# A change to a kernel

A Trainium2 kernel in Tile for eight cores. Each change is traced through the code before it is run; then its result is given, and at the end why.

## The inputs

From the reference program:

~~~python
kernel_name = 'mk_seq_postln_d1_jaxref_r8_c66989'
~~~

The reference program's inputs, by name, type and shape, before any split over the cores:

~~~text
L0_attn_x: bfloat16 [2, 1024, 128]
L0_attn_qkv_w: bfloat16 [384, 128]
L0_attn_qkv_b: bfloat16 [384]
L0_attn_out_w: bfloat16 [128, 128]
L0_attn_out_b: bfloat16 [128]
L0_ffn_ln1_weight: bfloat16 [128]
L0_ffn_ln1_bias: bfloat16 [128]
L0_ffn_ln2_weight: bfloat16 [128]
L0_ffn_ln2_bias: bfloat16 [128]
L0_ffn_qkv_weight: bfloat16 [256, 128]
L0_ffn_proj_weight: bfloat16 [128, 128]
L0_ffn_router_weight: bfloat16 [128, 8]
L0_ffn_moe_w1: bfloat16 [8, 128, 512]
L0_ffn_moe_w2: bfloat16 [8, 512, 128]
~~~

## The kernel

This version passes the check below.

~~~python
import numpy as np
import ml_dtypes
import concourse.bass as bass
import concourse.tile as tile
from concourse import mybir
from concourse.kernels.custom_comms.mesh import tile_mesh_allgather_device
F32 = mybir.dt.float32
BF16 = mybir.dt.bfloat16
ACTF = mybir.ActivationFunctionType
OP = mybir.AluOpType
AX = mybir.AxisListType
GROUPS = [list(range(8))]
EPS = 1e-5
CAP = 640.0
def input_shard_spec():
    return {}
def _slots(c):
    pair = (c & 4) | ((c & 2) ^ 2)
    quad = (c & 4) ^ 4
    return [c, c ^ 1, pair, pair + 1, quad, quad + 1, quad + 2, quad + 3]
def _tables():
    bf = ml_dtypes.bfloat16
    slopes = 0.5 ** np.arange(16, dtype=np.float64)
    idx = np.arange(128)
    eye = np.eye(128)
    upper = (idx[:, None] < idx[None, :]).astype(np.float64)
    center = eye - 1.0 / 128.0
    head = ((idx[:, None] // 8) == np.arange(16)[None, :]).astype(np.float64)
    first = np.concatenate([eye, head], axis=1).astype(bf)
    sq = np.concatenate([upper, np.ones((128, 128)), center], axis=1).astype(bf)
    dec = np.exp(-slopes[None, :, None] * np.abs(idx[:, None, None] - idx[None, None, :]))
    dec = dec.reshape(128, 2048).astype(bf)
    fq = np.stack([np.exp(-slopes[None, :] * (128 - idx[:, None])), np.exp(-slopes[None, :] * idx[:, None]), np.ones((128, 16))], axis=2)
    stat = fq.reshape(128, 48).astype(np.float32)
    per = np.zeros((8, 128, 224 + 8), np.float32)
    for c in range(8):
        f = np.zeros((128, 7, 16, 2))
        for t, j in enumerate(_slots(c)[1:]):
            if j > c:
                f[:, t, :, 0] = np.exp(-slopes[None, :] * (128 * (j - c - 1) + idx[:, None]))
            else:
                f[:, t, :, 1] = np.exp(-slopes[None, :] * (128 * (c - j) - idx[:, None]))
        per[c, :, :224] = f.reshape(128, 224)
        per[c, :, 224:232] = (np.arange(8) < c).astype(np.float32)
    return first, sq, dec, stat, per
def kernel(tc, ins, outs):
    nc = tc.nc
    out = outs[0]
    ins = {k: v[:] for k, v in ins.items()}
    x = ins["L0_attn_x"]
    first_np, sq_np, dec_np, stat_np, per_np = _tables()
    first_d = nc.inline_tensor(first_np, name="tab_first")
    sq_d = nc.inline_tensor(sq_np, name="tab_sq")
    dec_d = nc.inline_tensor(dec_np, name="tab_dec")
    stat_d = nc.inline_tensor(stat_np, name="tab_stat")
    per_d = nc.inline_tensor(per_np, name="tab_per")
    pid = nc.sync.partition_id()
    PE, ACT, DVE, POOL = (mybir.EngineType.PE, mybir.EngineType.Activation, mybir.EngineType.DVE, mybir.EngineType.Pool)
    with (
        nc.allow_non_contiguous_dma("small vectors"),
        nc.allow_low_precision("bf16 matmul operands"),
        tc.sbuf_pool(name="const", bufs=1) as cp,
        tc.sbuf_pool(name="work", bufs=2) as wp,
        tc.sbuf_pool(name="probs", bufs=4) as pp,
        tc.psum_pool(name="ps_s", bufs=2) as ps_s,
        tc.psum_pool(name="ps_a", bufs=2) as ps_a,
        tc.psum_pool(name="ps_m", bufs=2) as ps_m,
    ):
        def ct(shape, dt, name):
            return cp.tile(shape, dt, name=name)
        def wt(shape, dt, name):
            return wp.tile(shape, dt, name=name, tag=name)
        def mt(shape, dt, name):
            return ps_m.tile(shape, dt, name=name, tag="m")
        first = ct([128, 144], BF16, "first")
        nc.scalar.dma_start(out=first[:], in_=first_d[:])
        ident, head = first[:, 0:128], first[:, 128:144]
        qw_n = ct([128, 3, 128], BF16, "qw_n")
        nc.scalar.dma_start(out=qw_n[:], in_=ins["L0_attn_qkv_w"].rearrange("(a p) d -> p a d", p=128))
        qbr = ct([1, 16, 3, 8], BF16, "qbr")
        nc.scalar.dma_start(out=qbr[:].rearrange("p h e d -> p (h e d)"), in_=ins["L0_attn_qkv_b"].unsqueeze(0))
        sq = ct([128, 384], BF16, "sq")
        nc.scalar.dma_start(out=sq[:], in_=sq_d[:])
        upper, ones, center = (sq[:, i * 128:(i + 1) * 128] for i in range(3))
        c2 = (pid & 4) + 2 - (pid & 2)
        c4 = 4 - (pid & 4)
        c1 = (pid & 6) + 1 - (pid & 1)
        xo_n = [ct([128, 128], BF16, f"xo_n{b}") for b in range(2)]
        nc.sync.dma_start(out=xo_n[0][:], in_=x[0, bass.ds(pid * 128, 128), :])
        xn1 = ct([128, 2, 128], BF16, "xn1")
        nc.sync.dma_start(out=xn1[:], in_=x[:, bass.ds(c1 * 128, 128), :].rearrange("b p d -> p b d"))
        xn2 = [ct([128, 2, 128], BF16, f"xn2{b}") for b in range(2)]
        xn4 = [ct([128, 4, 128], BF16, f"xn4{b}") for b in range(2)]
        per = ct([128, 232], F32, "per")
        dec = ct([128, 2, 1024], BF16, "dec")
        for b in range(2):
            nc.sync.dma_start(out=xn2[b][:], in_=x[b, bass.ds(c2 * 128, 256), :].rearrange("(n p) d -> p n d", p=128))
            if b == 0:
                nc.sync.dma_start(out=per[:], in_=per_d[bass.ds(pid, 1)].rearrange("o p f -> (o p) f"))
                nc.sync.dma_start(out=dec[:].rearrange("p a f -> p (a f)"), in_=dec_d[:])
            nc.sync.dma_start(out=xn4[b][:], in_=x[b, bass.ds(c4 * 128, 512), :].rearrange("(n p) d -> p n d", p=128))
            if b == 0:
                nc.sync.dma_start(out=xo_n[1][:], in_=x[1, bass.ds(pid * 128, 128), :])
        stat = ct([128, 48], F32, "stat")
        nc.sync.dma_start(out=stat[:], in_=stat_d[:])
        rows = ct([4, 128], BF16, "rows")
        for r, nm in enumerate(["L0_ffn_ln1_weight", "L0_ffn_ln1_bias", "L0_ffn_ln2_weight", "L0_ffn_ln2_bias"]):
            nc.sync.dma_start(out=rows[r:r + 1, :], in_=ins[nm].unsqueeze(0))
        orow = ct([1, 128], BF16, "orow")
        nc.sync.dma_start(out=orow[:], in_=ins["L0_attn_out_b"].unsqueeze(0))
        ow_n = ct([128, 128], BF16, "ow_n")
        nc.sync.dma_start(out=ow_n[:], in_=ins["L0_attn_out_w"])
        w2_n = ct([128, 2, 128], BF16, "w2_n")
        nc.sync.dma_start(out=w2_n[:], in_=ins["L0_ffn_qkv_weight"].rearrange("(a p) d -> p a d", p=128))
        pw_n = ct([128, 128], BF16, "pw_n")
        nc.sync.dma_start(out=pw_n[:], in_=ins["L0_ffn_proj_weight"])
        rw_b = ct([128, 8], BF16, "rw_b")
        nc.sync.dma_start(out=rw_b[:], in_=ins["L0_ffn_router_weight"])
        m1 = ct([128, 8, 512], BF16, "m1")
        nc.sync.dma_start(out=m1[:], in_=ins["L0_ffn_moe_w1"].rearrange("e d f -> d e f"))
        m2 = ct([128, 8, 4, 128], BF16, "m2")
        nc.sync.dma_start(out=m2[:], in_=ins["L0_ffn_moe_w2"].rearrange("e (c p) d -> p e c d", p=128))
        fq = stat[:].rearrange("p (h s) -> p h s", s=3)
        ftab = per[:, 0:224].rearrange("p (t h s) -> p t h s", t=7, h=16)
        before = per[:, 224:232]
        xTo = [ct([128, 128], BF16, f"xTo{b}") for b in range(2)]
        xTg = [{1: ct([128, 1, 128], BF16, f"xTa{b}"), 2: ct([128, 2, 128], BF16, f"xTb{b}"), 4: ct([128, 4, 128], BF16, f"xTc{b}")} for b in range(2)]
        kTg = [{0: ct([128, 1, 128], BF16, f"kTo{b}"), 1: ct([128, 1, 128], BF16, f"kTa{b}"), 2: ct([128, 2, 128], BF16, f"kTb{b}"), 4: ct([128, 4, 128], BF16, f"kTc{b}")} for b in range(2)]
        qx = [[ct([128, 8, 128], BF16, f"qx{b}{g}") for g in range(2)] for b in range(2)]
        v0 = [ct([128, 16, 9], BF16, f"v0{b}") for b in range(2)]
        vv = [[ct([128, 16, 2, 9], BF16, f"vv{b}_{t}") for t in range(1, 8)] for b in range(2)]
        wT = ct([128, 3, 16, 8], BF16, "wT")
        wqT, wkT, wvT = (wT[:, i].rearrange("p h d -> p (h d)") for i in range(3))
        hm = ct([128, 16, 128], BF16, "hm")
        mhalf = ct([128, 1], F32, "mhalf")
        one_sq = ct([128, 128], BF16, "one_sq")
        qbp = ct([128, 3, 16, 8], BF16, "qbp")
        btm = ct([128, 128], BF16, "btm")
        fin = [ct([128, 128], BF16, f"fin{b}") for b in range(2)]
        gat = [ct([128, 8, 128], BF16, f"gat{b}") for b in range(2)]
        idf = ct([128, 128], F32, "idf")
        cenf = ct([128, 128], F32, "cenf")
        qs_ = {}
        L = {}
        acc, oo = {}, {}
        SCALE = float(1 / np.sqrt(8.0))
        def xt_of(b, k):
            return xTo[b][:].unsqueeze(1) if k == 0 else xTg[b][k][:]
        def copy(eng, dst, src):
            if eng is nc.scalar:
                nc.scalar.activation(dst, src, ACTF.Identity)
            else:
                eng.tensor_copy(dst, src)
        def load_x(b, k, eng):
            n = max(k, 1)
            src = {0: xo_n[b][:].unsqueeze(1), 1: xn1[:, b:b + 1, :], 2: xn2[b][:], 4: xn4[b][:]}[k]
            p1 = mt([128, n, 128], BF16, "ps_xt")
            for i in range(n):
                nc.tensor.transpose(p1[:, i, :], src[:, i, :], ident)
            copy(eng, xt_of(b, k), p1[:])
        def make_k(b, k, eng):
            n = max(k, 1)
            p2 = mt([128, n, 128], F32, "ps_k")
            nc.tensor.matmul(p2[:].rearrange("p n j -> p (n j)"), wkT, xt_of(b, k).rearrange("p n j -> p (n j)"), start=True, stop=True)
            copy(eng, kTg[b][k][:], p2[:])
        def make_q(b, eng):
            p3 = mt([128, 128], F32, "ps_q")
            nc.tensor.matmul(p3[:], wqT, xTo[b][:], start=True, stop=False)
            nc.tensor.matmul(p3[:], qbp[:, 0].rearrange("p h d -> p (h d)"), one_sq[:], start=False, stop=True)
            qs = qs_[b] = ct([128, 128], BF16, f"qs{b}")
            if eng is nc.scalar:
                nc.scalar.activation(qs[:], p3[:], ACTF.Identity, scale=SCALE)
            else:
                nc.vector.tensor_scalar(qs[:], p3[:], SCALE, None, op0=OP.mult)
        def make_qx(b, g, lo=0, hi=8):
            nc.vector.tensor_tensor(qx[b][g][:, lo:hi], qs_[b][:].unsqueeze(1).broadcast_to([128, hi - lo, 128]), hm[:, 8 * g + lo:8 * g + hi], op=OP.mult)
        def make_v(b, ts, eng):
            p4 = mt([128, len(ts), 16, 8], F32, "ps_v")
            for i, t in enumerate(ts):
                k = 0 if t == 0 else 1 if t == 1 else 2 if t < 4 else 4
                nc.tensor.matmul(p4[:, i].rearrange("p h d -> p (h d)"), xt_of(b, k)[:, t - k, :], wvT, start=True, stop=True)
            for i, t in enumerate(ts):
                if t == 0:
                    nc.vector.tensor_copy(v0[b][:, :, 0:8], p4[:, i])
                else:
                    eng.tensor_tensor(
                        vv[b][t - 1][:, :, :, 0:8],
                        p4[:, i].unsqueeze(2).broadcast_to([128, 16, 2, 8]),
                        ftab[:, t - 1].unsqueeze(3).broadcast_to([128, 16, 2, 8]),
                        op=OP.mult)
        def kblock(b, t):
            k = 0 if t == 0 else 1 if t == 1 else 2 if t < 4 else 4
            return kTg[b][k][:, t - k, :]
        chunks = [(0, t, g) for t in range(8) for g in range(2)] + [(1, t, g) for g in range(2) for t in range(8)]
        prob = {}
        def score(i):
            b, t, g = chunks[i]
            sp = ps_s.tile([128, 2, 512], F32, name="sp", tag="s")
            for j in range(2):
                nc.tensor.matmul(sp[:, j, :], kblock(b, t), qx[b][g][:, 4 * j:4 * j + 4, :].rearrange("p s n -> p (s n)"), start=True, stop=True)
            pr = prob[i] = pp.tile([128, 8, 128], BF16, name="pr", tag="pr")
            nc.scalar.activation(pr[:].rearrange("p h n -> p (h n)"), sp[:].rearrange("p r n -> p (r n)"), ACTF.Exp)
        def decay(i):
            b, t, g = chunks[i]
            pd = wt([128, 8, 128], BF16, "pd")
            nc.vector.tensor_mul(pd[:].rearrange("p h n -> p (h n)"), prob[i][:].rearrange("p h n -> p (h n)"), dec[:, g, :])
            prob[i] = pd
        def apply_v(i):
            b, t, g = chunks[i]
            pr = prob.pop(i)
            fresh = b not in acc
            if fresh:
                acc[b] = ps_a.tile([128, 16, 27], F32, name=f"acc{b}", tag="a")
            for hh in range(8):
                h = 8 * g + hh
                if t == 0:
                    nc.tensor.matmul(acc[b][:, h, 18:27], pr[:, hh, :], v0[b][:, h, :], start=(fresh and hh == 0), stop=False, skip_group_check=True)
                else:
                    nc.tensor.matmul(acc[b][:, h, 0:18], pr[:, hh, :], vv[b][t - 1][:, h].rearrange("p s d -> p (s d)"), start=(fresh and hh == 0), stop=(t == 7), skip_group_check=True)
        def finish_attn(b, h0, n):
            a = acc[b][:, h0:h0 + n]
            if b not in oo:
                oo[b] = ct([128, 16, 8], BF16, f"o{b}")
            t1 = wt([128, n, 3, 9], F32, f"t1_{n}")
            nc.vector.tensor_tensor(t1[:], a.rearrange("p h (s d) -> p h s d", s=3),
                                    fq[:, h0:h0 + n].unsqueeze(3).broadcast_to([128, n, 3, 9]), op=OP.mult)
            t2 = wt([128, n, 9], F32, f"t2_{n}")
            nc.vector.tensor_reduce(t2[:], t1[:].rearrange("p h s d -> p h d s"), axis=AX.X, op=OP.add)
            rc = wt([128, n, 1], F32, f"rc_{n}")
            nc.vector.reciprocal(rc[:], t2[:, :, 8:9])
            nc.vector.tensor_tensor(oo[b][:, h0:h0 + n, :], t2[:, :, 0:8], rc[:].broadcast_to([128, n, 8]), op=OP.mult)
        def late1():
            psr = mt([128, 8], BF16, "ps_rows")
            nc.tensor.transpose(psr[:, 0:4], rows[:], ident[0:4, 0:4])
            cols = ct([128, 4], F32, "cols")
            nc.vector.tensor_copy(cols[:], psr[:, 0:4])
            L["l1w"], L["l1b"], L["l2w"], L["l2b"] = (cols[:, i:i + 1] for i in range(4))
        def late_bv():
            bvp = mt([128, 1], F32, "ps_bv")
            nc.tensor.matmul(bvp[:], qbp[:, 2].rearrange("p h d -> p (h d)"), one_sq[:, 0:1], start=True, stop=True)
            bvb = L["bvb"] = ct([128, 1], BF16, "bvb")
            nc.vector.tensor_copy(bvb[:], bvp[:])
        def late2():
            p = mt([128, 4, 128], BF16, "ps_lw")
            for i, w in enumerate([ow_n[:], pw_n[:], w2_n[:, 0, :], w2_n[:, 1, :]]):
                nc.tensor.transpose(p[:, i, :], w, ident)
            lw = L["lw"] = ct([128, 4, 128], BF16, "lw")
            nc.vector.tensor_copy(lw[:], p[:])
            L["woT"] = lw[:, 0, :]
            wp = L["wpT"] = ct([128, 128], BF16, "wpTh")
            nc.gpsimd.tensor_scalar(wp[:], lw[:, 1, :], 0.5, None, op0=OP.mult)
        def scale_weights():
            w2T = L["w2T"] = L["lw"][:, 2:4, :].rearrange("p a c -> p (a c)")
            w2s = L["w2s"] = ct([128, 256], BF16, "w2s")
            nc.vector.tensor_scalar(w2s[:], w2T, L["l1w"], None, op0=OP.mult)
            bb = L["bb"] = ct([128, 128], BF16, "bb")
            nc.gpsimd.tensor_copy(bb[:], L["l1b"].broadcast_to([128, 128]))
            rwf = L["rwf"] = ct([128, 8], F32, "rwf")
            nc.gpsimd.tensor_copy(rwf[:], rw_b[:])
            rws = L["rws"] = ct([128, 8], F32, "rws")
            nc.vector.tensor_scalar(rws[:], rw_b[:], L["l2w"], None, op0=OP.mult)
            lbb = L["lbb"] = ct([128, 128], F32, "lbb")
            nc.gpsimd.tensor_copy(lbb[:], L["l2b"].broadcast_to([128, 128]))
        def late3():
            bb, w2T, w2s = L["bb"], L["w2T"], L["w2s"]
            pb = mt([128, 256], F32, "ps_b")
            nc.tensor.matmul(pb[:], bb[:], w2T, start=True, stop=True)
            b2 = L["b2"] = ct([128, 8, 4, 8], F32, "b2")
            nc.vector.tensor_copy(b2[:].rearrange("p g e d -> p (g e d)"), pb[:])
            pc = mt([128, 256], F32, "ps_c")
            nc.tensor.matmul(pc[:], center, w2s[:], start=True, stop=True)
            w2c = L["w2c"] = ct([128, 256], BF16, "w2c")
            nc.vector.tensor_copy(w2c[:], pc[:])
        def late4():
            pt = mt([1, 128], F32, "ps_t")
            nc.tensor.matmul(pt[:], L["bvb"][:], L["woT"], start=True, stop=True)
            nc.vector.tensor_tensor(btm[0:1, :], pt[:], orow[:], op=OP.add)
            rwf, rws, lbb = L["rwf"], L["rws"], L["lbb"]
            pr = mt([128, 2, 8], F32, "ps_rw")
            nc.tensor.matmul(pr[:, 0, :], cenf[:], rws[:], start=True, stop=True)
            nc.tensor.matmul(pr[:, 1, :], lbb[:], rwf[:], start=True, stop=True)
            rwc = ct([128, 2, 8], F32, "rwc")
            nc.vector.tensor_copy(rwc[:], pr[:])
            L["rwc"], L["lb"] = rwc[:, 0, :], rwc[:, 1, :]
        def var_of(src, name):
            st = wt([128, 6], F32, "st")
            nc.vector.bn_stats(st[:], src)
            mv = wt([128, 2], F32, "mv" + name)
            return st, mv
        def rsqrt(mv, name, a, c):
            ve = wt([128, 1], F32, "ve" + name)
            nc.vector.tensor_scalar(ve[:], mv[:, 1:2], a, c, op0=OP.mult, op1=OP.add)
            rs = wt([128, 1], F32, "rs" + name)
            nc.gpsimd.tensor_tensor(rs[:], ve[:], mhalf[:], op=OP.pow)
            return rs
        S_ = {0: {}, 1: {}}
        def pre_y(b):
            pyy = mt([128, 2, 128], F32, "ps_y")
            xo = xTo[b][:]
            nc.tensor.matmul(pyy[:, 0, :], xo, ident, start=True, stop=False, skip_group_check=True)
            nc.tensor.matmul(pyy[:, 0, :], one_sq[:], btm[:], start=False, stop=False, skip_group_check=True)
            nc.tensor.matmul(pyy[:, 1, :], ident, xo, start=False, stop=False, skip_group_check=True)
            nc.tensor.matmul(pyy[:, 1, :], btm[:], one_sq[:], start=False, stop=False, skip_group_check=True)
            S_[b]["py"] = pyy
        def post_attn(b):
            S = S_[b]
            late_act = nc.scalar if b == 1 else nc.vector
            p = mt([128, 128], BF16, "ps_oT")
            nc.tensor.transpose(p[:], oo[b][:].rearrange("p h d -> p (h d)"), ident)
            oT = wt([128, 128], BF16, "oT")
            nc.vector.tensor_copy(oT[:], p[:])
            yield
            pyy = S["py"]
            nc.tensor.matmul(pyy[:, 0, :], oT[:], L["woT"], start=False, stop=False, skip_group_check=True)
            nc.tensor.matmul(pyy[:, 1, :], L["woT"], oT[:], start=False, stop=True, skip_group_check=True)
            py, pyT = pyy[:, 0, :], pyy[:, 1, :]
            st, mv = var_of(py, "a")
            yT = wt([128, 128], BF16, "yT")
            nc.vector.tensor_copy(yT[:], pyT)
            nc.vector.bn_aggr(mv[:], st[:])
            rs1 = rsqrt(mv, "n", 1.0 + EPS, EPS * EPS)
            rs0 = rsqrt(mv, "a", 1.0, EPS)
            yield
            pq = mt([128, 256], F32, "ps_q2")
            nc.tensor.matmul(pq[:], yT[:], L["w2c"][:], start=True, stop=True)
            yield
            q2 = ct([128, 8, 4, 8], F32, f"q2_{b}")
            bias = L["b2"] if b == 0 else S_[0]["b2"]
            nc.vector.scalar_tensor_tensor(q2[:].rearrange("p g e d -> p (g e d)"), pq[:], rs1[:], bias[:].rearrange("p g e d -> p (g e d)"), op0=OP.mult, op1=OP.add)
            o2 = wt([128, 8, 2, 8], BF16, "o2")
            x1 = S["x1"] = ct([128, 128], F32, f"x1_{b}")
            if b == 0:
                nc.vector.tensor_scalar(o2[:], q2[:, :, 3:4, :].broadcast_to([128, 8, 2, 8]), 2.0, None, op0=OP.mult)
                nc.vector.tensor_scalar(x1[:], py, mv[:, 0:1], rs0[:], op0=OP.subtract, op1=OP.mult)
                v02 = S["v02"] = ct([128, 8, 1, 8], F32, "v02")
                nc.gpsimd.tensor_scalar(v02[:], q2[:, :, 3:4, :], 2.0, None, op0=OP.mult)
                b21 = S["b2"] = ct([128, 8, 4, 8], F32, "b21")
                nc.gpsimd.tensor_copy(b21[:, :, 0:2, :], L["b2"][:, :, 0:2, :])
                nc.gpsimd.tensor_tensor(b21[:, :, 2:4, :], L["b2"][:, :, 2:4, :], q2[:, :, 2:4, :], op=OP.subtract)
            else:
                pr2 = wt([128, 8, 2, 8], F32, "pr2")
                nc.vector.tensor_tensor(pr2[:], q2[:, :, 0:2, :], q2[:, :, 2:3, :].broadcast_to([128, 8, 2, 8]), op=OP.mult)
                vm = wt([128, 8, 1, 8], F32, "vm")
                nc.gpsimd.tensor_tensor(vm[:], q2[:, :, 3:4, :], S_[0]["v02"][:], op=OP.add)
                d = wt([128, 8, 2], F32, "d")
                nc.vector.tensor_reduce(d[:], pr2[:], axis=AX.X, op=OP.add)
                th = wt([128, 8, 2], F32, "th")
                nc.scalar.activation(th[:], d[:], ACTF.Tanh, scale=float(0.5 / np.sqrt(8.0)))
                nc.vector.tensor_scalar(x1[:], py, mv[:, 0:1], rs0[:], op0=OP.subtract, op1=OP.mult)
                yield
                tm = wt([128, 8, 2, 8], F32, "tm")
                nc.vector.tensor_tensor(tm[:], q2[:, :, 3:4, :].broadcast_to([128, 8, 2, 8]), th[:].unsqueeze(3).broadcast_to([128, 8, 2, 8]), op=OP.mult)
                nc.vector.tensor_tensor(o2[:], tm[:], vm[:].broadcast_to([128, 8, 2, 8]), op=OP.add)
            yield
            ph = mt([128, 2, 128], F32, "ps_h")
            nc.tensor.matmul(ph[:, 0, :], idf[:], x1[:], start=True, stop=False, skip_group_check=True)
            if b == 0:
                yield
            nc.tensor.matmul(ph[:, 1, :], x1[:], idf[:], start=False, stop=False, skip_group_check=True)
            p = mt([128, 128], BF16, "ps_o2T")
            nc.tensor.transpose(p[:], o2[:].rearrange("p g j d -> p (g j d)"), ident)
            o2T = wt([128, 128], BF16, "o2T")
            nc.vector.tensor_copy(o2T[:], p[:])
            yield
            nc.tensor.matmul(ph[:, 0, :], o2T[:], L["wpT"][:], start=False, stop=False, skip_group_check=True)
            nc.tensor.matmul(ph[:, 1, :], L["wpT"][:], o2T[:], start=False, stop=True, skip_group_check=True)
            hh, hhT = ph[:, 0, :], ph[:, 1, :]
            st, mv = var_of(hh, "b")
            nc.vector.bn_aggr(mv[:], st[:])
            rs = rsqrt(mv, "b", 1.0, EPS)
            hT = wt([128, 128], F32, "hT")
            copy(late_act, hT[:], hhT)
            yield
            base = S["base"] = ct([128, 128], F32, f"base_{b}")
            z = wt([128, 128], BF16, "z")
            pl = mt([128, 8], F32, "ps_l")
            nc.tensor.matmul(pl[:], hT[:], L["rwc"], start=True, stop=True)
            nc.vector.tensor_scalar(z[:], hh, mv[:, 0:1], rs[:], op0=OP.subtract, op1=OP.mult)
            if b == 0:
                nc.vector.tensor_add(base[:], hh, x1[:])
            yield
            p = mt([128, 128], BF16, "ps_zT") if b == 0 else ps_s.tile([128, 128], BF16, name="ps_zT1", tag="s")
            nc.tensor.transpose(p[:], z[:], ident)
            lg = ct([128, 8], F32, f"lg{b}")
            nc.vector.scalar_tensor_tensor(lg[:], pl[:], rs[:], L["lb"], op0=OP.mult, op1=OP.add)
            mx = wt([128, 8], F32, "mx")
            nc.vector.max(mx[:], lg[:])
            x2 = S["x2"] = ct([128, 128], BF16, f"x2_{b}")
            if b == 1:
                nc.scalar.activation(x2[:], p[:], ACTF.Identity, scale=L["l2w"], bias=L["l2b"])
            selb = wt([128, 8], BF16, "selb")
            nc.vector.tensor_scalar(selb[:], lg[:], mx[:, 1:2], None, op0=OP.is_ge)
            if b == 0:
                nc.vector.tensor_scalar(x2[:], p[:], L["l2w"], L["l2b"], op0=OP.mult, op1=OP.add)
            yield
            pc = mt([128, 2, 8], F32, "ps_cnt")
            nc.tensor.matmul(pc[:, 1, :], ones, selb[:], start=True, stop=True)
            nc.tensor.matmul(pc[:, 0, :], upper, selb[:], start=True, stop=True)
            cnt = ct([128, 8], BF16, f"cnt_{b}")
            nc.vector.tensor_copy(cnt[:], pc[:, 1, :])
            pos = ct([128, 8], F32, f"pos_{b}")
            nc.vector.tensor_copy(pos[:], pc[:, 0, :])
            ng = ct([128, 1], F32, f"ng{b}")
            nc.vector.tensor_scalar(ng[:], mx[:, 0:1], mx[:, 1:2], -0.5, op0=OP.add, op1=OP.mult)
            if b == 1:
                nc.vector.tensor_add(base[:], hh, x1[:])
            tw = ct([128, 8], F32, f"tw{b}")
            S["lg"], S["ng"] = lg, ng
            every = ct([128, 8, 8], BF16, f"every_{b}")
            tile_mesh_allgather_device(tc, every[:], cnt[:], "R p f -> S p R f", replica_groups=GROUPS)
            S["pos"], S["every"], S["tw"], S["selb"] = pos, every, tw, selb
            yield
        def gate_tanh(b):
            nc.scalar.activation(S_[b]["tw"][:], S_[b]["lg"][:], ACTF.Tanh, bias=S_[b]["ng"][:])
        def gates(b):
            S = S_[b]
            w = S["w"] = ct([128, 8], F32, f"w_{b}")
            nc.vector.tensor_scalar(w[:], S["tw"][:], 0.5, 0.5, op0=OP.mult, op1=OP.add)
            nc.vector.tensor_mul(w[:], w[:], S["selb"][:])
        def weights(b):
            S = S_[b]
            tmp = wt([128, 8, 8], F32, "rtmp")
            nc.vector.tensor_tensor(tmp[:], S["every"][:].rearrange("p r e -> p e r"), before.unsqueeze(1).broadcast_to([128, 8, 8]), op=OP.mult)
            r0 = wt([128, 8], F32, "r0")
            nc.vector.tensor_reduce(r0[:], tmp[:], axis=AX.X, op=OP.add)
            if b == 0:
                r1 = wt([128, 8], F32, "r1")
                nc.vector.tensor_reduce(r1[:], S["every"][:].rearrange("p r e -> p e r"), axis=AX.X, op=OP.add)
                lim = S["lim"] = ct([128, 8], F32, "lim")
                nc.vector.tensor_scalar(lim[:], r1[:], -1.0, CAP - 0.5, op0=OP.mult, op1=OP.add)
            else:
                lim = S_[0]["lim"]
            S["r0"], S["lim"] = r0, lim
        def weights2(b):
            S = S_[b]
            r0, lim = S["r0"], S["lim"]
            pf = wt([128, 8], F32, "pf")
            nc.vector.tensor_add(pf[:], S["pos"][:], r0[:])
            kp = wt([128, 8], F32, "kp")
            if b == 0:
                nc.vector.tensor_scalar(kp[:], pf[:], CAP, None, op0=OP.is_lt)
            else:
                nc.vector.tensor_tensor(kp[:], pf[:], lim[:], op=OP.is_lt)
            wk = S["wk"] = ct([128, 8], F32, f"wk_{b}")
            nc.vector.tensor_mul(wk[:], kp[:], S["w"][:])
        hid, up = {}, {}
        def gemm1(b, e2):
            g = ps_s.tile([128, 2, 4, 128], F32, name="g", tag="s")
            for j in range(2):
                for c in range(4):
                    nc.tensor.matmul(g[:, j, c, :], m1[:, 2 * e2 + j, 128 * c:128 * c + 128], S_[b]["x2"][:], start=True, stop=True)
            ac = hid[b, e2] = pp.tile([128, 2, 4, 128], BF16, name="ac", tag="ac")
            nc.scalar.activation(ac[:].rearrange("p j c n -> p (j c n)"), g[:].rearrange("p j c n -> p (j c n)"), ACTF.Gelu)
        def gemm2(b, e2):
            if (b, e2) == (1, 3):
                up[b, e2] = mt([128, 2, 128], F32, "ps_e1")[:]
            elif (b, e2) == (1, 2):
                up[b, e2] = ps_a.tile([128, 2, 128], F32, name="ps_e", tag="a")[:]
            elif e2 % 2 == 0:
                p = ps_a.tile([128, 4, 128], F32, name="ps_e", tag="a")
                up[b, e2], up[b, e2 + 1] = p[:, 0:2, :], p[:, 2:4, :]
            p = up[b, e2]
            for j in range(2):
                for c in range(4):
                    nc.tensor.matmul(p[:, j, :], hid[b, e2][:, j, c, :], m2[:, 2 * e2 + j, c, :], start=(c == 0), stop=(c == 3))
        def combine(b, e):
            S = S_[b]
            if e == 0:
                S["am"] = ct([128, 128], F32, f"am_{b}")
            prev = S["base"] if e == 0 else S["am"]
            nc.vector.scalar_tensor_tensor(S["am"][:], up[b, e // 2][:, e % 2, :], S["wk"][:, e:e + 1], prev[:], op0=OP.mult, op1=OP.add)
        def final_stats(b):
            am = S_[b]["am"]
            st, mv = var_of(am[:], "c")
            nc.vector.bn_aggr(mv[:], st[:])
            S_[b]["mv"], S_[b]["rs"] = mv, rsqrt(mv, "c", 1.0, EPS)
        def final_out(b):
            S = S_[b]
            nc.vector.tensor_scalar(fin[b][:], S["am"][:], S["mv"][:, 0:1], S["rs"][:], op0=OP.subtract, op1=OP.mult)
            tile_mesh_allgather_device(tc, gat[b][:], fin[b][:], "R (a n) d -> S (R a) n d", {"n": 8}, replica_groups=GROUPS)
            nc.sync.dma_start(out=out[b].rearrange("(p n) d -> p n d", n=8), in_=gat[b][:])
        def keep_warm(n):
            w = ps_s.tile([128, 512], F32, name="wps", tag="s")
            for _ in range(n):
                nc.tensor.matmul(w[:], warm[:, 0:128], warm[:], start=True, stop=True)
        with tc.manual_schedule(engines={PE, ACT, DVE, POOL}):
            warm = ct([128, 512], BF16, "warm")
            nc.vector.memset(warm[:], 0.0)
            nc.vector.memset(qbp[:], 0.0)
            nc.vector.memset(btm[:], 0.0)
            nc.gpsimd.memset(one_sq[:], 1.0)
            nc.gpsimd.memset(mhalf[:], -0.5)
            keep_warm(7)
            nc.vector.tensor_copy(hm[:, 0:8], head[:, 0:8].unsqueeze(2).broadcast_to([128, 8, 128]))
            nc.vector.tensor_copy(qbp[0:1], qbr[:].rearrange("p h e d -> p e h d"))
            nc.gpsimd.tensor_copy(hm[:, 8:16], head[:, 8:16].unsqueeze(2).broadcast_to([128, 8, 128]))
            ps = mt([128, 3, 128], BF16, "ps_qw")
            for a in range(3):
                nc.tensor.transpose(ps[:, a, :], qw_n[:, a, :], ident)
            nc.vector.tensor_copy(wT[:], ps[:].rearrange("p a c -> p (a c)").rearrange("p (h e d) -> p e h d", e=3, d=8))
            for b in range(2):
                nc.gpsimd.memset(v0[b][:, :, 8:9], 1.0)
            for b in range(2):
                for t in range(1, 8):
                    nc.gpsimd.tensor_copy(vv[b][t - 1][:, :, :, 8:9], ftab[:, t - 1].unsqueeze(3))
            nc.gpsimd.tensor_copy(idf[:], ident)
            nc.gpsimd.tensor_copy(cenf[:], center)
            load_x(0, 0, nc.scalar)
            make_q(0, nc.scalar)
            make_k(0, 0, nc.scalar)
            make_qx(0, 0, 0, 4)
            make_qx(0, 0, 4, 8)
            load_x(0, 1, nc.scalar)
            score(0)
            make_qx(0, 1)
            make_k(0, 1, nc.vector)
            chain0 = post_attn(0)
            stages = {
                0: lambda: (make_v(0, [0], nc.vector), load_x(0, 2, nc.vector)),
                1: lambda: (make_k(0, 2, nc.vector), make_v(0, [1], nc.vector), decay(0)),
                2: lambda: (load_x(0, 4, nc.vector), decay(1)),
                3: lambda: make_v(0, [2, 3], nc.vector),
                4: lambda: make_k(0, 4, nc.vector),
                5: lambda: make_v(0, [4, 5], nc.vector),
                6: lambda: make_v(0, [6, 7], nc.vector),
                7: lambda: load_x(1, 0, nc.vector),
                8: lambda: (make_k(1, 0, nc.vector), make_q(1, nc.vector)),
                9: lambda: (load_x(1, 1, nc.vector), load_x(1, 2, nc.vector), make_qx(1, 0)),
                10: lambda: (make_v(1, [0], nc.vector), make_k(1, 1, nc.vector)),
                11: lambda: (make_k(1, 2, nc.vector), late1(), make_qx(1, 1)),
                12: lambda: (load_x(1, 4, nc.vector), make_v(1, [1], nc.vector)),
                13: lambda: (make_v(1, [2, 3], nc.vector), late_bv()),
                14: lambda: make_k(1, 4, nc.vector),
                15: lambda: (late2(), make_v(1, [4, 5], nc.vector)),
                16: lambda: (make_v(1, [6, 7], nc.vector), scale_weights()),
                17: lambda: (decay(16), finish_attn(0, 0, 16)),
                18: lambda: late3(),
                19: lambda: late4(),
                20: lambda: (next(chain0), pre_y(0)),
                21: lambda: next(chain0),
                22: lambda: next(chain0),
                23: lambda: next(chain0),
                24: lambda: next(chain0),
                25: lambda: (decay(24), next(chain0)),
                26: lambda: next(chain0),
                28: lambda: next(chain0),
                29: lambda: (finish_attn(1, 0, 8), next(chain0)),
                30: lambda: (next(chain0), pre_y(1)),
            }
            ready = {}
            for i in range(32):
                ready.setdefault(i + (4 if i < 2 else 2 if chunks[i][1] == 0 else 1), []).append(i)
            for i in range(32):
                if i + 1 < 32:
                    score(i + 1)
                for j in ready.get(i, []):
                    apply_v(j)
                if i in stages:
                    stages[i]()
            apply_v(31)
            finish_attn(1, 8, 8)
            gemm1(0, 0)
            gate_tanh(0)
            gemm1(0, 1)
            chain1 = post_attn(1)
            next(chain1)
            gates(0)
            next(chain1)
            gemm1(0, 2)
            gemm2(0, 0)
            weights(0)
            next(chain1)
            gemm1(0, 3)
            gemm2(0, 1)
            next(chain1)
            next(chain1)
            gemm2(0, 2)
            gemm2(0, 3)
            next(chain1)
            weights2(0)
            next(chain1)
            keep_warm(3)
            combine(0, 0)
            combine(0, 1)
            next(chain1)
            keep_warm(1)
            next(chain1)
            combine(0, 2)
            next(chain1)
            gemm1(1, 0)
            gemm1(1, 1)
            gate_tanh(1)
            gemm1(1, 2)
            gemm1(1, 3)
            for e2 in range(4):
                gemm2(1, e2)
            for e in range(3, 8):
                combine(0, e)
            gates(1)
            weights(1)
            weights2(1)
            final_stats(0)
            combine(1, 0)
            combine(1, 1)
            final_out(0)
            for e in range(2, 8):
                combine(1, e)
            final_stats(1)
            final_out(1)
~~~

## The check

Each version is built for the chip and then run in the instruction-level simulator with its race detector on. The run must end, and the outputs must be finite and agree with the reference within bounds. A version can fail by a data race, a semaphore race, a deadlock, NaN or inf, wrong values, a read of memory that it has not written, or a refusal by the build. The simulator fills memory that was never written with NaN and refuses most reads of bytes that still belong to an earlier tile. Tile gives a tile its slot at its first write; tiles of one tag take their slots in the order in which the code first writes them, while other ready work may be reordered; a deadlock over slots is found when the kernel is built.

## Change 1, to the kernel above

~~~diff
--- before.py
+++ after.py
@@ -179,6 +179,10 @@
             for i, t in enumerate(ts):
                 k = 0 if t == 0 else 1 if t == 1 else 2 if t < 4 else 4
                 nc.tensor.matmul(p4[:, i].rearrange("p h d -> p (h d)"), xt_of(b, k)[:, t - k, :], wvT, start=True, stop=True)
+            if eng is nc.gpsimd:
+                vf = wt([128, 2, 16, 8], F32, "vf")
+                nc.vector.tensor_copy(vf[:, 0:len(ts)], p4[:])
+                p4 = vf
             for i, t in enumerate(ts):
                 if t == 0:
                     nc.vector.tensor_copy(v0[b][:, :, 0:8], p4[:, i])
@@ -221,11 +225,16 @@
             a = acc[b][:, h0:h0 + n]
             if b not in oo:
                 oo[b] = ct([128, 16, 8], BF16, f"o{b}")
-            t1 = wt([128, n, 3, 9], F32, f"t1_{n}")
-            nc.vector.tensor_tensor(t1[:], a.rearrange("p h (s d) -> p h s d", s=3),
-                                    fq[:, h0:h0 + n].unsqueeze(3).broadcast_to([128, n, 3, 9]), op=OP.mult)
+            k = 2 if n == 16 else 3
+            t1 = wt([128, n, k, 9], F32, f"t1_{n}")
+            nc.vector.tensor_tensor(t1[:], a[:, :, 0:9 * k].rearrange("p h (s d) -> p h s d", s=k),
+                                    fq[:, h0:h0 + n, 0:k].unsqueeze(3).broadcast_to([128, n, k, 9]), op=OP.mult)
             t2 = wt([128, n, 9], F32, f"t2_{n}")
-            nc.vector.tensor_reduce(t2[:], t1[:].rearrange("p h s d -> p h d s"), axis=AX.X, op=OP.add)
+            if n == 16:
+                nc.vector.tensor_add(t2[:], t1[:, :, 0, :], a[:, :, 18:27])
+                nc.vector.tensor_add(t2[:], t2[:], t1[:, :, 1, :])
+            else:
+                nc.vector.tensor_reduce(t2[:], t1[:].rearrange("p h s d -> p h d s"), axis=AX.X, op=OP.add)
             rc = wt([128, n, 1], F32, f"rc_{n}")
             nc.vector.reciprocal(rc[:], t2[:, :, 8:9])
             nc.vector.tensor_tensor(oo[b][:, h0:h0 + n, :], t2[:, :, 0:8], rc[:].broadcast_to([128, n, 8]), op=OP.mult)
@@ -392,6 +401,9 @@
             nc.vector.tensor_scalar(selb[:], lg[:], mx[:, 1:2], None, op0=OP.is_ge)
             if b == 0:
                 nc.vector.tensor_scalar(x2[:], p[:], L["l2w"], L["l2b"], op0=OP.mult, op1=OP.add)
+            ng = ct([128, 1], F32, f"ng{b}")
+            nc.vector.tensor_scalar(ng[:], mx[:, 0:1], mx[:, 1:2], -0.5, op0=OP.add, op1=OP.mult)
+            S["lg"], S["ng"] = lg, ng
             yield
             pc = mt([128, 2, 8], F32, "ps_cnt")
             nc.tensor.matmul(pc[:, 1, :], ones, selb[:], start=True, stop=True)
@@ -400,18 +412,15 @@
             nc.vector.tensor_copy(cnt[:], pc[:, 1, :])
             pos = ct([128, 8], F32, f"pos_{b}")
             nc.vector.tensor_copy(pos[:], pc[:, 0, :])
-            ng = ct([128, 1], F32, f"ng{b}")
-            nc.vector.tensor_scalar(ng[:], mx[:, 0:1], mx[:, 1:2], -0.5, op0=OP.add, op1=OP.mult)
             if b == 1:
                 nc.vector.tensor_add(base[:], hh, x1[:])
-            tw = ct([128, 8], F32, f"tw{b}")
-            S["lg"], S["ng"] = lg, ng
             every = ct([128, 8, 8], BF16, f"every_{b}")
             tile_mesh_allgather_device(tc, every[:], cnt[:], "R p f -> S p R f", replica_groups=GROUPS)
-            S["pos"], S["every"], S["tw"], S["selb"] = pos, every, tw, selb
+            S["pos"], S["every"], S["selb"] = pos, every, selb
             yield
         def gate_tanh(b):
-            nc.scalar.activation(S_[b]["tw"][:], S_[b]["lg"][:], ACTF.Tanh, bias=S_[b]["ng"][:])
+            tw = S_[b]["tw"] = ct([128, 8], F32, f"tw{b}")
+            nc.scalar.activation(tw[:], S_[b]["lg"][:], ACTF.Tanh, bias=S_[b]["ng"][:])
         def gates(b):
             S = S_[b]
             w = S["w"] = ct([128, 8], F32, f"w_{b}")
@@ -466,9 +475,16 @@
         def combine(b, e):
             S = S_[b]
             if e == 0:
-                S["am"] = ct([128, 128], F32, f"am_{b}")
-            prev = S["base"] if e == 0 else S["am"]
-            nc.vector.scalar_tensor_tensor(S["am"][:], up[b, e // 2][:, e % 2, :], S["wk"][:, e:e + 1], prev[:], op0=OP.mult, op1=OP.add)
+                S["am"], S["an"] = ct([128, 128], F32, f"am_{b}"), ct([128, 128], F32, f"an_{b}")
+            src, w = up[b, e // 2][:, e % 2, :], S["wk"][:, e:e + 1]
+            if e == 1:
+                nc.vector.tensor_scalar(S["an"][:], src, w, None, op0=OP.mult)
+                return
+            dst = S["an"] if e in (3, 5) else S["am"]
+            prev = S["base"] if e == 0 else dst
+            nc.vector.scalar_tensor_tensor(dst[:], src, w, prev[:], op0=OP.mult, op1=OP.add)
+            if e == 5:
+                nc.vector.tensor_add(S["am"][:], S["am"][:], S["an"][:])
         def final_stats(b):
             am = S_[b]["am"]
             st, mv = var_of(am[:], "c")
@@ -490,7 +506,7 @@
             nc.vector.memset(btm[:], 0.0)
             nc.gpsimd.memset(one_sq[:], 1.0)
             nc.gpsimd.memset(mhalf[:], -0.5)
-            keep_warm(7)
+            keep_warm(6)
             nc.vector.tensor_copy(hm[:, 0:8], head[:, 0:8].unsqueeze(2).broadcast_to([128, 8, 128]))
             nc.vector.tensor_copy(qbp[0:1], qbr[:].rearrange("p h e d -> p e h d"))
             nc.gpsimd.tensor_copy(hm[:, 8:16], head[:, 8:16].unsqueeze(2).broadcast_to([128, 8, 128]))
@@ -515,6 +531,7 @@
             make_qx(0, 1)
             make_k(0, 1, nc.vector)
             chain0 = post_attn(0)
+            V1 = nc.gpsimd
             stages = {
                 0: lambda: (make_v(0, [0], nc.vector), load_x(0, 2, nc.vector)),
                 1: lambda: (make_k(0, 2, nc.vector), make_v(0, [1], nc.vector), decay(0)),
@@ -523,33 +540,33 @@
                 4: lambda: make_k(0, 4, nc.vector),
                 5: lambda: make_v(0, [4, 5], nc.vector),
                 6: lambda: make_v(0, [6, 7], nc.vector),
-                7: lambda: load_x(1, 0, nc.vector),
+                7: lambda: (load_x(1, 0, nc.vector), late1()),
                 8: lambda: (make_k(1, 0, nc.vector), make_q(1, nc.vector)),
                 9: lambda: (load_x(1, 1, nc.vector), load_x(1, 2, nc.vector), make_qx(1, 0)),
                 10: lambda: (make_v(1, [0], nc.vector), make_k(1, 1, nc.vector)),
-                11: lambda: (make_k(1, 2, nc.vector), late1(), make_qx(1, 1)),
-                12: lambda: (load_x(1, 4, nc.vector), make_v(1, [1], nc.vector)),
-                13: lambda: (make_v(1, [2, 3], nc.vector), late_bv()),
+                11: lambda: (make_k(1, 2, nc.vector), late_bv(), make_qx(1, 1)),
+                12: lambda: (late2(), load_x(1, 4, nc.vector)),
+                13: lambda: (make_v(1, [1], V1), scale_weights()),
                 14: lambda: make_k(1, 4, nc.vector),
-                15: lambda: (late2(), make_v(1, [4, 5], nc.vector)),
-                16: lambda: (make_v(1, [6, 7], nc.vector), scale_weights()),
-                17: lambda: (decay(16), finish_attn(0, 0, 16)),
-                18: lambda: late3(),
-                19: lambda: late4(),
-                20: lambda: (next(chain0), pre_y(0)),
-                21: lambda: next(chain0),
+                15: lambda: late3(),
+                16: lambda: (late4(), make_v(1, [2, 3], V1)),
+                17: lambda: (finish_attn(0, 0, 16), decay(16)),
+                18: lambda: make_v(1, [4, 5], V1),
+                19: lambda: (next(chain0), pre_y(0)),
+                20: lambda: next(chain0),
+                21: lambda: (next(chain0), make_v(1, [6, 7], V1)),
                 22: lambda: next(chain0),
                 23: lambda: next(chain0),
                 24: lambda: next(chain0),
-                25: lambda: (decay(24), next(chain0)),
-                26: lambda: next(chain0),
-                28: lambda: next(chain0),
-                29: lambda: (finish_attn(1, 0, 8), next(chain0)),
-                30: lambda: (next(chain0), pre_y(1)),
+                25: lambda: (next(chain0), decay(24)),
+                27: lambda: next(chain0),
+                28: lambda: (next(chain0), finish_attn(1, 0, 8)),
+                29: lambda: next(chain0),
+                30: lambda: pre_y(1),
             }
             ready = {}
             for i in range(32):
-                ready.setdefault(i + (4 if i < 2 else 2 if chunks[i][1] == 0 else 1), []).append(i)
+                ready.setdefault(i + (4 if chunks[i][1] == 0 else 1), []).append(i)
             for i in range(32):
                 if i + 1 < 32:
                     score(i + 1)
@@ -564,34 +581,31 @@
             gemm1(0, 1)
             chain1 = post_attn(1)
             next(chain1)
+            gemm1(0, 2)
             gates(0)
             next(chain1)
-            gemm1(0, 2)
+            weights(0)
+            next(chain1)
+            gemm1(0, 3)
             gemm2(0, 0)
-            weights(0)
-            next(chain1)
-            gemm1(0, 3)
+            next(chain1)
+            next(chain1)
             gemm2(0, 1)
-            next(chain1)
-            next(chain1)
             gemm2(0, 2)
+            next(chain1)
+            weights2(0)
+            next(chain1)
             gemm2(0, 3)
-            next(chain1)
-            weights2(0)
-            next(chain1)
-            keep_warm(3)
             combine(0, 0)
             combine(0, 1)
             next(chain1)
             keep_warm(1)
             next(chain1)
+            gate_tanh(1)
             combine(0, 2)
             next(chain1)
-            gemm1(1, 0)
-            gemm1(1, 1)
-            gate_tanh(1)
-            gemm1(1, 2)
-            gemm1(1, 3)
+            for e2 in range(4):
+                gemm1(1, e2)
             for e2 in range(4):
                 gemm2(1, e2)
             for e in range(3, 8):
@@ -599,11 +613,11 @@
             gates(1)
             weights(1)
             weights2(1)
+            for e in range(6):
+                combine(1, e)
             final_stats(0)
-            combine(1, 0)
-            combine(1, 1)
-            final_out(0)
-            for e in range(2, 8):
+            for e in range(6, 8):
                 combine(1, e)
             final_stats(1)
+            final_out(0)
             final_out(1)
~~~

### Trace

1. The diff by hunk.
 - `make_v`: for `eng is nc.gpsimd`, a DVE copy from PSUM `p4` to a new work tile `vf` ([128,2,16,8] F32, 2 slots).
 - `finish_attn`: n=16 uses `k=2` products and two adds; n=8 is unchanged.
 - `post_attn`: `ng`, `lg` move one segment earlier; `tw` is created in `gate_tanh`.
 - `combine`: second accumulator `an`.
 - `keep_warm(7)` becomes 6.
 - `stages`: late work moves earlier, batch 1 V blocks go through Pool and are spread to stages 13, 16, 18 and 21; chain0 starts at 19 instead of 20. PSUM tag "m" (2 slots) is touched.
 - `ready`: every t==0 chunk is applied at i+4.
 - Tail: order of `gemm1`, `gemm2`, chain1, `combine` and the final calls; tags "s", "a", "m", "ac".

2. `make_v` operands. `nc.vector.tensor_copy(vf[:, 0:len(ts)], p4[:])` has equal shapes [128,len,16,8]. After `p4 = vf`, Pool reads `vf` and `ftab`, both SBUF, and writes `vv`, SBUF. The Trainium skill's PSUM page bars GpSimd from PSUM; Pool never touches the PSUM tile here. For `ts=[1]` only index 0 of `vf` is read, and it was written. Four `vf` tiles rotate over two slots, each read only by its own following Pool multiplies. Legal.

3. `finish_attn(0, 0, 16)`. `a[:, :, 0:18]` splits into [16,2,9] and meets `fq[:, 0:16, 0:2]`. The third factor of `fq` is `np.ones`, so adding `a[:, :, 18:27]` raw gives the same sum. That `tensor_add` has one PSUM input (`a`) and one SBUF input. Stage 17 follows the apply of chunk 15 at iteration 16, and chunks 0 and 1 were applied at 4 and 5. Values hold.

4. `ready` and the accumulation start. For batch 1, chunk 17 now comes first, at iteration 18, with t=1, hh=0, `start=True`. Chunk 16 is applied at 20 with `fresh` False. The start clears the bits of the single bank (16·27·4 = 1728 bytes) before any other batch 1 write, so later first writes overwrite and then add. Chunk 24 is applied at 28, after `decay(24)` at 25. For `finish_attn(1, 0, 8)` at 28, heads 0..7 are complete once chunk 23 is applied at 24. Closed.

5. Slots of "pr" (4). At iteration 17 `score(18)` runs with pr16 and pr17 live, making three; `decay(16)` follows in that stage and frees pr16. At 25 pr24, pr25 and pr26 are live before `decay(24)`. The pd tiles are 16 (17 to 20) and 24 (25 to 28), never more than two. Closed.

6. V arrival. Chunk 17 (t=1) at 18 needs stage 13; chunk 18 (t=2) at 19 needs stage 16; chunk 20 (t=4) at 21 needs stage 18; chunk 22 (t=6) at 23 needs stage 21. Each producer is written before its consumer.

7. Late-work names. `late1` (7) sets l1w..l2b; `late_bv` (11) sets bvb; `late2` (12) sets lw; `scale_weights` (13) reads lw, l1w and l2w; `late3` (15) reads bb, w2s; `late4` (16) reads bvb, woT, rws; `pre_y(0)` (19) reads btm. All ordered.

8. chain0 segment count. For b=0 the yields end segments at: oT, rs0, pq, the o2/x1 block, the first `ph` matmul, o2T, hT, z, ng, end: ten. The stages calling `next(chain0)` are 19, 20, 21, 22, 23, 24, 25, 27, 28, 29: ten. `x2`, `lg` and `ng` exist before `gemm1(0, 0)` and `gate_tanh(0)`.

9. Tag "m" has two slots: `ps_m` has `bufs=2` and every `mt` uses `tag="m"`. By stage:
 - 16: pt, pr, ps_v, each consumed in its own stage.
 - 18: ps_v, drained into vf.
 - 19: ps_oT, drained into oT, then `pre_y(0)` writes pyy. One held.
 - 20: segment 2 adds to pyy and reads it in `bn_stats` and the `yT` copy; no new tile. pyy stays held because `x1` still reads `py` in segment 4.
 - 21: segment 3 writes pq with `nc.tensor.matmul(pq[:], yT[:], L["w2c"][:], ...)`, then yields. Two held. The same stage then calls `make_v(1, [6, 7], V1)`, whose first act is `p4 = mt(...)` and a matmul into it: a third tile.

10. Can the third tile get a slot? A release of pq needs the DVE `scalar_tensor_tensor(q2..., pq[:], ...)`; a release of pyy needs the DVE `tensor_scalar(x1[:], py, ...)`. Both are in segment 4, called at stage 22. On DVE the instruction written before them is stage 21's `nc.vector.tensor_copy(vf[:, 0:len(ts)], p4[:])`. That copy waits for the ps_v matmuls on PE, which wait for a slot.
 The cycle is: PE ps_v matmul → release of pq or pyy → DVE q2/x1 → DVE vf copy (earlier in DVE's order) → PE ps_v matmul.

11. Could DVE take q2 before the vf copy? q2's own inputs (pq, rs1, b2) would be ready, so a free scheduler could break the cycle. The whole body is under `tc.manual_schedule(engines={PE, ACT, DVE, POOL})`, which names DVE and PE; its body is not printed, but its name and the hand-placed stages point to written order on those engines. The code also avoids a third "m" tile elsewhere: `ps_zT1` is moved to `ps_s` for b=1, exactly where ph (kept for the later `base`) and pl would fill both "m" slots.
 Before the change, segments 2, 3 and 4 sat in stages 21, 22 and 23 with no other `mt` between pq and q2. The suspicion stands.

12. Remaining chain0 spots. At 23 to 25 ph is held, at 24 with ps_o2T. At 27 ph and pl are held, and ph's last reads (z and base) are in that segment, before ps_zT at 28. No further third tile.

13. Tail. chain1 has ten segments and ten `next` calls. `gate_tanh(1)` follows the ninth, which has set lg and ng. `gemm2(1, 0)` needs up[0,0]'s slot, released after `combine(0, 3)`, which on DVE follows `combine(0, 2)` and waits on nothing in `gemm2(1, *)`. The "ac" tag has four slots, and all of batch 0's `gemm2` precede `gemm1(1, 0)`. At the tail pyy(1) with ps_oT or pq makes two "m" tiles. Closed.

14. `combine`: e=1 writes an; e=3 and 5 add to it; e=0, 2 and 4 build am; e=5 merges; 6 and 7 continue in am. `final_stats(0)` keeps mv and rs in one of two slots until `final_out(0)`, with only batch 1's beside them. Values hold.

15. Weighing. One fault was found: a third "m" tile at stage 21 whose slot depends on DVE work written behind that tile's own drain. Under the written order it holds on every schedule and is met at the build. The remaining doubt is whether the builder may reorder DVE. The forecast is a deadlock over PSUM slots.

Verdict before the run: it deadlocks (chance of passing: 5 in 100).

### Result

The version deadlocked.

~~~text
concourse.bass_interp.DeadlockException: Deadlock detected!
Tile ps_v_734 (needed by I-735, InstMatmult from kernel.py::181) is waiting for a slot of tag 'm' of pool 'ps_m' (bufs=2); all of that tag's slots are held by ps_q2_732, ps_y_677.
If the tiles on a line above must be live at the same time, raise bufs= for their tag or give some of them another tag.
Core 0, ins I-736, InstMatmult from kernel.py::181 deadlocked waiting for instruction I-735, InstMatmult from kernel.py::181 to start in instruction I-736
Core 0, ins I-738, InstTensorCopy from kernel.py::184 deadlocked waiting for instruction I-735, InstMatmult from kernel.py::181 to complete in instruction I-738
Core 0, ins I-738, InstTensorCopy from kernel.py::184 deadlocked waiting for instruction I-736, InstMatmult from kernel.py::181 to complete in instruction I-738
Core 0, ins I-739, InstTensorTensor from kernel.py::190 deadlocked waiting for instruction I-738, InstTensorCopy from kernel.py::184 to complete in instruction I-739
Core 0, ins I-740, InstTensorTensor from kernel.py::190 deadlocked waiting for instruction I-738, InstTensorCopy from kernel.py::184 to complete in instruction I-740
Core 0, ins I-740, InstTensorTensor from kernel.py::190 deadlocked waiting for instruction I-739, InstTensorTensor from kernel.py::190 to start in instruction I-740
Core 0, ins I-742, InstMatmult from kernel.py::204 deadlocked waiting for instruction I-736, InstMatmult from kernel.py::181 to start in instruction I-742
Core 0, ins I-743, InstMatmult from kernel.py::204 deadlocked waiting for instruction I-742, InstMatmult from kernel.py::204 to start in instruction I-743
Core 0, ins I-745, InstActivation from kernel.py::206 deadlocked waiting for instruction I-742, InstMatmult from kernel.py::204 to complete in instruction I-745
Core 0, ins I-745, InstActivation from kernel.py::206 deadlocked waiting for instruction I-743, InstMatmu
~~~

## Trying a fix

Steps 9 and 10 found it: in stage 21, `ps_y_677` and `ps_q2_732` hold both "m" slots. `ps_v_734` (I-735, line 181) lacks one, and its drain I-738 (line 184) precedes q2. Draining ps_v before pq is written cures it; chunk 22 still gets its V.

~~~diff
--- before.py
+++ after.py
@@ -555,5 +555,5 @@
                 19: lambda: (next(chain0), pre_y(0)),
                 20: lambda: next(chain0),
-                21: lambda: (next(chain0), make_v(1, [6, 7], V1)),
+                21: lambda: (make_v(1, [6, 7], V1), next(chain0)),
                 22: lambda: next(chain0),
                 23: lambda: next(chain0),
~~~

ps_v takes the slot that ps_oT left, and its DVE copy needs only its two matmuls. pq then takes that slot, so at most two "m" tiles are held. The fourth `vf` waits only for the Pool multiplies of stage 16. chain0 keeps ten segments, and vv blocks 6 and 7 are ready before iteration 23. Recounting tags "a", "s", "pr" and "ac" finds no second cycle; a fault hidden behind the early deadlock is the remaining risk. Chance of passing: 88 in 100.

The patched version passed the check.

The pass confirms that draining `ps_v` before `pq` is written cures the deadlock, and that no second one lay behind it; the patched version was not run on a chip. Nothing of the change is undone. What goes is `pq` being issued ahead of that V work: its matmul now waits for the drain. "needs only its two matmuls" is false: the copy also waits for its `vf` slot, as the forecast says two sentences later.

## Why change 1 failed

When all slots of a tag are held, a new tile gets one only if the reads that free it do not wait, by data or by engine order, for work that needs the new tile. Tag `m` has two slots by `bufs=2`, and the order comes from the hand-ordered schedule: that DVE keeps it is read from the code, and the deadlock and the pass agree. Before the change no `mt` call stood between `pq` and its read in `q2`, so that read never had a blocked drain ahead of it.

On a chip. The build stops while the instructions are being ordered, so no program exists and nothing reaches a chip.

The trace in hindsight. Steps 9 and 10 decided it, and both hold. Step 9 is right on why `pyy` stays: `x1` in segment 4 still reads `py`.

Step 5 names only two of the four `pd` tiles: those of chunks 0 and 1 live from iteration 1 to 4 and from 2 to 5. Its bound of two still holds.

Step 11 rested on the unprinted body of `tc.manual_schedule`, taken to keep DVE in written order; the deadlock agrees with that reading, and so does the patched version, which passes with only the order inside stage 21 changed.

Step 13 is right on "up[0,0]'s slot, released after `combine(0, 3)`". `up[b, e2 + 1] = p[:, 2:4, :]` shares one tile between e2 0 and 1, so it holds experts 0 to 3, and `combine(0, 3)` is its last reader.

To carry over. When an extra tile of a tag is moved into a hand-ordered pipeline stage, list which tiles of that tag are still held there. If they fill its slots, check whether the reads that free a slot wait for the new tile, as they do when they are written behind its own drain on the same in-order engine.
